# A change to a kernel

A Trainium2 kernel in Tile. Each change is traced through the code before it is run; then its result is given, and at the end why.

## The inputs

The reference program's inputs, by name, type and shape:

~~~text
x: float32 [32, 128, 128]
ctx_1024: float32 [32, 128, 128]
L0_attn_qn_w: float32 [128]
L0_attn_qn_b: float32 [128]
L0_attn_q_w: float32 [128, 128]
L0_attn_q_b: float32 [128]
L0_attn_kvn_w: float32 [128]
L0_attn_kvn_b: float32 [128]
L0_attn_kv_w: float32 [128, 256]
L0_attn_kv_b: float32 [256]
L0_attn_out_w: float32 [128, 128]
L0_attn_out_b: float32 [128]
L0_attn_ln_w: float32 [8]
L0_attn_ln_b: float32 [8]
L0_attn_rh_w: float32 [128, 1]
L0_attn_rh_b: float32 [1]
L0_xattn_w_kv: float32 [128, 2048]
L0_xattn_w_q: float32 [128, 1024]
L0_xattn_w_out1: float32 [1024, 128]
L0_xattn_w_out2: float32 [128, 128]
L0_xattn_gamma: float32 [128]
L0_ffn_router_weight: float32 [16, 128]
L0_ffn_e_bias: float32 [16]
L0_ffn_gate_w: float32 [16, 64, 128]
L0_ffn_up_w: float32 [16, 64, 128]
L0_ffn_down_w: float32 [16, 128, 64]
L0_ffn_sh_gate_w: float32 [128, 128]
L0_ffn_sh_up_w: float32 [128, 128]
L0_ffn_sh_down_w: float32 [128, 128]
L1_attn_w_qkv: float32 [384, 128]
L1_attn_w_out: float32 [128, 128]
L1_attn_sorf_signs: float32 [16, 4, 3, 64]
L1_attn_sorf_scales: float32 [16, 4, 64]
L1_xattn_w_q: float32 [128, 128]
L1_xattn_b_q: float32 [128]
L1_xattn_w_k: float32 [128, 128]
L1_xattn_b_k: float32 [128]
L1_xattn_w_v: float32 [128, 128]
L1_xattn_b_v: float32 [128]
L1_xattn_w_o: float32 [128, 128]
L1_xattn_b_o: float32 [128]
L1_ffn_gate_w: float32 [16, 128]
L1_ffn_expert_bias: float32 [16]
L1_ffn_w1: float32 [16, 128, 128]
L1_ffn_w2: float32 [16, 128, 128]
L1_ffn_w3: float32 [16, 128, 128]
L1_ffn_sw1: float32 [128, 128]
L1_ffn_sw2: float32 [128, 128]
L1_ffn_sw3: float32 [128, 128]
~~~

## The kernel

This version passes the check below. Parts that the changes do not touch are left out, as marked.

~~~python
from contextlib import ExitStack, contextmanager
import numpy as np
import concourse.bass as bass
import concourse.tile as tile
from concourse import mybir
from concourse._compat import with_exitstack
F32 = mybir.dt.float32
I32 = mybir.dt.int32
AF = mybir.ActivationFunctionType
ALU = mybir.AluOpType
AX = mybir.AxisListType
B, S, D = 32, 128, 128
T = B * S
GB = 4
GT = GB * S
NG = T // GT
NH, HD = 16, 8
XC, XD = 8, 64
E = 16
BIG = 1e30
def _constants():
# ... lines 22 to 47 left out
    pair, part = (p % HD) // 2, p % 2
# ... lines 49 to 57 left out
def _swap(w):
    return w.reshape(*w.shape[:-1], -1, 2)[..., ::-1].reshape(w.shape)
def _layout(i):
    col = lambda v: np.asarray(v).reshape(128, 1)
    rows = lambda v, n: np.broadcast_to(np.asarray(v).reshape(1, -1), (128, n))
    chunks = lambda w: w.reshape(-1, 128, w.shape[-1]).transpose(1, 0, 2).reshape(128, -1)
    i = {k: np.asarray(v) for k, v in i.items()}
    kvw, kvb = i["L0_attn_kv_w"], i["L0_attn_kv_b"]
    xkv = i["L0_xattn_w_kv"]
# ... lines 67 to 72 stand in the diff
            "qn_w": col(i["L0_attn_qn_w"]),
            "qn_b": col(i["L0_attn_qn_b"]),
            "kvn_w": col(i["L0_attn_kvn_w"]),
# ... lines 76 to 107 left out
            "tiles": rows(128 * np.arange(8, dtype=np.float32), 8),
# ... lines 109 to 130 left out
        "w0f": {
            "r": i["L0_ffn_router_weight"].T,
            "g": i["L0_ffn_gate_w"].reshape(1024, 128).T,
            "u": i["L0_ffn_up_w"].reshape(1024, 128).T,
            "d": chunks(i["L0_ffn_down_w"].transpose(0, 2, 1).reshape(1024, 128)),
# ... lines 136 to 141 stand in the diff
        "w1f": {
            "r": i["L1_ffn_gate_w"].T,
            "gud": np.stack(
# ... lines 145 to 156 left out
def _spans(pieces):
    out, at = {}, 0
# ... lines 159 to 163 left out
    def __init__(self, tile_, spans):
        self.tile, self.spans = tile_, spans
# ... lines 166 to 172 left out
def general_decoder(ctx: ExitStack, tc: tile.TileContext, ins, spans, out: bass.AP):
    nc = tc.nc
    res = ctx.enter_context(tc.tile_pool(name="res", bufs=1))
    st = ctx.enter_context(tc.tile_pool(name="st", bufs=4))
    psum = ctx.enter_context(tc.tile_pool(name="psum", bufs=1, space=bass.MemoryType.PSUM))
    def sm(shape, name):
        return psum.tile(shape, F32, name=name, tag="sm", bufs=3)
    def sc(shape, name):
        return psum.tile(shape, F32, name=name, tag="sc", bufs=5)
    mm = nc.tensor.matmul
    def load(name, eng, tag=None):
        n = ins[name].shape[1]
        t = res.tile([128, n], F32, name="in_" + name, tag=tag or name)
        eng.dma_start(out=t, in_=ins[name])
        return _Pieces(t, spans[name])
    x = [res.tile([128, GT], F32, name=f"x{g}") for g in range(NG)]
    cx = [res.tile([128, GT], F32, name=f"ctx{g}") for g in range(NG)]
# ... lines 190 to 192 left out
    K = load("const", nc.sync)
# ... lines 194 to 196 left out
    W0X = load("w0x", nc.sync, "wide")
    load_groups(cx, ins["ctx"], nc.sync)
    W0F = load("w0f", nc.sync)
    W1A = load("w1a", nc.sync)
    W1X = load("w1x", nc.sync)
    ident = K["ident"]
    ones = res.tile([128, 128], F32, name="ones")
# ... lines 204 to 209 left out
        tiles = [res.tile(shape, F32, name=f"{name}{k}") for k in range(n)]
        for t in tiles:
            fill(t)
        turn = [0]
# ... lines 214 to 229 left out
        for _ in range(3):
# ... lines 231 to 240 left out
        mm(pc, lhsT=K["center"], rhs=src, start=True, stop=True)
# ... lines 242 to 255 left out
        _, ve = variance(sq, GB, 1e-5)
# ... lines 257 to 262 left out
    def rep(ap, n, at):
        ap = ap.unsqueeze(at)
        shape = list(ap.shape)
        shape[at] = n
        return ap.to_broadcast(shape)
    def values8(src, w, b):
        pv = sm([128, NH, HD], "pval")
        mm(pv, lhsT=src[:, bass.ts(b, S)], rhs=w, start=True, stop=True)
# ... lines 271 to 275 left out
        mm(po, lhsT=w, rhs=aT, start=True, stop=True)
# ... lines 277 to 289 left out
    def grouped(head, per=GB):
        made = {}
        def get(u):
            for h in (u // per, (u + 1) // per):
                if h not in made and h < NG * GB // per:
                    made[h] = head(h)
            return made[u // per]
        return get
    def attention8(wk, head, w_v, bv, scale, finish):
        made, aTs = grouped(head), {}
# ... lines 300 to 347 left out
        wk = phase("l0a")
# ... lines 349 to 450 left out
        wk = phase("l0x")
# ... lines 452 to 485 left out
        made, aTs = grouped(head, HB), {}
        halves = [slice(64 * r, 64 * r + 64) for r in range(2)]
# ... lines 488 to 589 left out
    NBR = 8
    def pick(v, n, k, desc):
        m = v.shape[1]
        eq = st.tile([128, m, n], F32, name=f"eq{n}", bufs=2)
        top = st.tile([128, m], F32, name=f"top{n}", bufs=2)
        for _ in range(k):
            nc.vector.tensor_reduce(top, v, AX.X, ALU.max)
            nc.vector.tensor_tensor(eq, v, rep(top, n, 2), ALU.is_equal)
            nc.vector.tensor_tensor(eq, eq, rep(desc, m, 1), ALU.mult)
            nc.vector.tensor_reduce(top, eq, AX.X, ALU.max)
            nc.vector.tensor_tensor(eq, eq, rep(top, n, 2), ALU.is_equal)
            nc.vector.scalar_tensor_tensor(v, eq, -BIG, v, ALU.mult, ALU.add)
    def picked(v):
        nc.vector.tensor_scalar(v, v, -0.1 * BIG, None, ALU.is_lt)
# ... lines 604 to 609 left out
        pairs = wk.tile([128, NBR * 4, 6], F32, name="pairs", bufs=2)
        for d, at in ((1, 0), (2, 3), (3, 5)):
            w = 4 - d
            nc.vector.tensor_tensor(pairs[:, :, at : at + w], v4[:, :, 0:w], v4[:, :, d:4], ALU.add)
        gs = wk.tile([128, NBR, 4], F32, name="gs", bufs=2)
# ... lines 615 to 621 left out
        den = st.tile([128, NBR], F32, name="den")
# ... lines 623 to 637 left out
        top = st.tile([128, NBR], F32, name="rtop")
# ... lines 639 to 641 left out
        den = st.tile([128, NBR], F32, name="den")
# ... lines 643 to 648 left out
        wk = phase(tag)
        nch = E // per
# ... lines 651 to 653 left out
        hs = [wk.tile([128, GT], F32, name=f"hx{g}", bufs=1) for g in range(NG)]
# ... lines 655 to 689 left out
                sg = wk.tile([128, GT], F32, name="sg", bufs=3)
# ... lines 691 to 708 left out
        wk = phase("l1a")
# ... lines 710 to 714 left out
        mm(p1, lhsT=had, rhs=w1, start=True, stop=True)
# ... lines 716 to 718 left out
        mm(p2, lhsT=had[:, 0:NF], rhs=w2, start=True, stop=True)
# ... lines 720 to 786 left out
        wk = phase("l1x")
# ... lines 788 to 807 left out
    def phase(name):
        return phases[-1].enter_context(tc.tile_pool(name=name, bufs=2, reuse_waits="tile"))
# ... lines 810 to 824 left out
def fast_decoder(ctx: ExitStack, tc: tile.TileContext, ins, spans, out: bass.AP):
    nc = tc.nc
    res = ctx.enter_context(tc.tile_pool(name="res", bufs=1))
    st = ctx.enter_context(tc.tile_pool(name="st", bufs=4))
    edge = ctx.enter_context(tc.tile_pool(name="edge", bufs=1, reuse_waits="tile"))
# ... lines 830 to 834 left out
    sm, sc, sums, quad = (of_psum(tag) for tag in ("sm", "sc", "sums", "quad"))
    last = [None]
    def mm(*args, **kw):
        last[0] = nc.tensor.matmul(*args, **kw)
# ... lines 839 to 845 left out
    def load(name, eng, pool=None):
        n = ins[name].shape[1]
        t = (pool or res).tile([128, n], F32, name="in_" + name, bufs=1)
        eng.dma_start(out=t, in_=ins[name])
        return _Pieces(t, spans[name])
    x = [res.tile([128, GB, D], F32, name=f"x{g}") for g in range(NG)]
    cx = [res.tile([128, GT], F32, name=f"ctx{g}") for g in range(NG)]
# ... lines 853 to 857 left out
    K = load("few", nc.sync)
    F = load("fast", nc.sync, res0)
    ident = K["ident"]
    WIDE = ins["w0x"].shape[1] + ins["w0f"].shape[1]
    def load_wide(eng, *names):
        t = res.tile([128, WIDE], F32, name="wide")
        at, out = 0, []
# ... lines 865 to 872 left out
    (W0X, load_w0x), (W0F, load_w0f), _ = load_wide(nc.sync, "w0x", "w0f")
# ... lines 874 to 894 left out
    halves = {}
    for e in (-0.5, 0.5):
        halves[e] = res.tile([128, 1], F32, name=f"half{len(halves)}")
# ... lines 898 to 907 left out
        tiles = [pool.tile(shape, F32, name=f"{name}{k}", bufs=1) for k in range(n)]
        for t in tiles:
            fill(t)
        turn = [0]
# ... lines 912 to 930 left out
        for _ in range(3):
# ... lines 932 to 948 left out
        parts = st.tile([128, n, 6], F32, name=f"parts{n}")
# ... lines 950 to 955 left out
    def normed(wk, g, mv, r, n=None, second=nc.gpsimd):
        if n is None:
            n = wk.tile([128, GB, D], F32, name="xn", bufs=2)
# ... lines 959 to 965 left out
        pt = sm([128, GB, S], "pxn")
        for b in range(GB):
            nc.tensor.transpose(pt[:, b, :], n[:, b, :], ident)
        pt = pt.rearrange("p b s -> p (b s)")
# ... lines 970 to 987 left out
    def rep(ap, n, at):
        ap = ap.unsqueeze(at)
        shape = list(ap.shape)
        shape[at] = n
        return ap.to_broadcast(shape)
# ... lines 993 to 1008 left out
    def pieces(stage, k):
        made = stage(k)
        if made is not None:
            yield from made
    def steps(*stages, between=(), as_written=None, others=()):
# ... lines 1014 to 1023 left out
        def one(s):
# ... lines 1025 to 1040 left out
            for several in now:
                several = list(several)
# ... lines 1043 to 1056 left out
        for s in range(end if as_written is None else as_written):
            one(s)
        if as_written is not None:
            engines = {getattr(mybir.EngineType, name) for name in ("PE", "DVE", "Activation", "Pool", *others)}
            with tc.manual_schedule(engines=engines):
# ... lines 1062 to 1067 stand in the diff
        AT_BUFS = 2 if checked else 1
        spread = with_ones(wk, 3)
        def weights(u):
            g, b = divmod(u, GB)
            tok = bass.ts(b, S)
            v, qb, k = made[g]
# ... lines 1074 to 1080 left out
            for n in range(2):
                e.append(wk.tile([128, 8, S], F32, name="e", bufs=E_BUFS))
# ... lines 1083 to 1113 left out
        mm(p, lhsT=bv.to_broadcast([128, 128]), rhs=w, start=True, stop=True)
# ... lines 1115 to 1121 left out
        NQ = 3 * D + 1
        spare = wk.tile([128, 8, S], F32, name="e", bufs=E_BUFS).rearrange("p h s -> p (h s)")
        spare = spare[:, 0 : D + 2 * NQ]
# ... lines 1125 to 1127 left out
        raw = fused["w"]
# ... lines 1129 to 1133 left out
        mm(pw, lhsT=fused["center"], rhs=wf, start=True, stop=False)
# ... lines 1135 to 1138 left out
        share = wk.tile([128, 1], F32, name="share", bufs=1)
# ... lines 1140 to 1148 left out
        mm(pm, lhsT=halves[0.5].to_broadcast([128, 128]), rhs=most, start=True, stop=True)
# ... lines 1150 to 1152 left out
        factors, xn, hs, backs, ys, sqs, made = {}, {}, {}, {}, {}, {}, {}
# ... lines 1154 to 1241 left out
        stages = norms, scaled, biased, turn_in, project, head_means, head_squares, head_norms, turn
        return *stages, *attention8(wk, scale, made, F["o0"], False)
    def l0_xattn(wk):
        scale = float(XD**-0.5)
        HB = 2
        HT = HB * S
        halves = [slice(64 * r, 64 * r + 64) for r in range(2)]
        dram = ctx.enter_context(tc.tile_pool(name="l0xd", bufs=3, space=bass.MemoryType.DRAM))
        factors, xn, hs, made, es, vs, avs, recs, shares, o1s, outs = ({} for _ in range(11))
# ... lines 1251 to 1257 left out
        def project(name, w, some=range(0, XC, 2), early=False):
# ... lines 1259 to 1383 left out
    def first_layers(after):
        wk = phase("l0", attention_psum)
        norms, scaled, biased, turn_in, project, head_means, head_squares, head_norms, turn, *stages = l0_attn(wk, load_others)
        weights, average, finish = stages
# ... lines 1388 to 1391 left out
        first = lambda stage: lambda g: stage(wk, g)
# ... lines 1393 to 1401 left out
        steps(
# ... lines 1403 to 1431 left out
            between=[
# ... lines 1433 to 1445 left out
                (lambda _: choose(0, 5), 30, 1, 11),
                (filled, 17, 1, NT // 4),
            ],
# ... lines 1449 to 1473 stand in the diff
        pl = sm([128, 2 * S], "logits")
        for c, rows in enumerate(quarters):
            mm(pl[rows], lhsT=r, rhs=sources[c // 2][:, bass.ts(c % 2, 2 * S)], start=True, stop=True)
        t = wk.tile([128, GT], F32, name=name, bufs=2)[:, 0 : 2 * S]
        nc.scalar.copy(t, pl)
        pt = sm([128, 2, S], "plogits")
# ... lines 1480 to 1486 stand in the diff
        v = wk.tile([128, NBR, E], F32, name="v", bufs=1)
        nc.vector.tensor_tensor(v, s, rep(P["e_bias"], NBR, 1), ALU.add)
        yield
        v4 = v.rearrange("p b (q e) -> p (b q) e", e=4)
        pairs = wk.tile([128, NBR * 4, 6], F32, name="pairs", bufs=1)
        for d, at in ((1, 0), (2, 3), (3, 5)):
            w = 4 - d
            nc.vector.tensor_tensor(pairs[:, :, at : at + w], v4[:, :, 0:w], v4[:, :, d:4], ALU.add)
            yield
# ... lines 1496 to 1508 stand in the diff
        den = st.tile([128, NBR], F32, name="den")
        nc.vector.tensor_reduce(den, v, AX.X, ALU.add)
        yield
        nc.vector.tensor_scalar(den, den, 1e-20, None, ALU.add)
        yield
        nc.vector.reciprocal(den, den)
# ... lines 1515 to 1519 left out
    def greatest(v):
        t = st.tile([128, NBR, E], F32, name=f"eq{E}", bufs=2)
        best, same = t[:, :, 0:8], t[:, :, 8:12]
        for b in range(NBR):
            nc.vector.max(best[:, b], v[:, b])
            if b % 2:
                yield
        nc.vector.tensor_tensor(same, best[:, :, 0:4], best[:, :, 1:5], ALU.is_equal)
        some = off[:, 0 : 4 * NBR].rearrange("p (b k) -> p b k", k=4)
        nc.vector.tensor_tensor(some, some, same, ALU.add)
        yield
        return best
    def route_softmax(lg, wk):
# ... lines 1533 to 1538 left out
        best = yield from greatest(v)
# ... lines 1540 to 1545 left out
        top = st.tile([128, NBR], F32, name="rtop")
# ... lines 1547 to 1552 left out
        den = st.tile([128, NBR], F32, name="den")
        nc.vector.tensor_reduce(den, v, AX.X, ALU.add)
        yield
        nc.vector.reciprocal(den, den)
        yield
        comb = wk.tile([128, NBR, E], F32, name="comb", bufs=1)
# ... lines 1559 to 1565 stand in the diff
        groups = lambda n: range(n * NBR // GB, (n + 1) * NBR // GB)
        xn, hs, combs, choices, weights, shares = {}, {}, {}, {}, {}, {}
        def norm(wk, g):
            xn[g] = yield from norm_factors(g)
# ... lines 1570 to 1576 stand in the diff
            lg = logits(wk, W.wider("r", 32), [hs[g] for g in groups(n)], "xn")
            choices[n] = route(lg, n)
# ... lines 1579 to 1588 stand in the diff
            if n not in combs:
                choose(n)
            comb = combs.pop(n)
            pt = sm([128, S], "pct")
            nc.tensor.transpose(pt, comb.rearrange("p b e -> p (b e)"), ident)
            cT = wk.tile([128, GT], F32, name="xn", bufs=2)[:, 0:S]
            nc.scalar.copy(cT, pt)
            for i, g in enumerate(groups(n)):
                weights[g] = dram.tile([E, GT], F32, name="combined")
                dst = bass.AP(weights[g].tensor, weights[g].offset, [[S, GB], [GT, E], [1, S]])
                nc.sync.dma_start(out=dst, in_=cT[bass.ts(i, GB * E), :])
        def fetch(wk, g):
            cd = weights.pop(g)
            shares[g] = []
            for c in range(0, nch, NS):
                t = wk.tile([128, NS, GT], F32, name="share", bufs=16 // NS)
                shares[g].append(t)
                rows = 128 // per
# ... lines 1607 to 1702 stand in the diff
            self.pool_of_owners = wk
        def two_wide(self):
            return (t.rearrange("p (k b e) -> p k b e", k=4, e=E) for t in self.wide())
# ... lines 1706 to 1716 stand in the diff
            yield
            v = edge.tile([128, NBR, E], F32, name="v", bufs=1)
            nc.vector.tensor_tensor(v, s, rep(P["expert_bias"], NBR, 1), ALU.add)
            yield
            best = yield from greatest(v)
            ones, t = self.two_wide()
            self.ones[n] = ones, t
# ... lines 1724 to 1726 left out
            mask = self.masks[n] = by_rows.tile([128, NBR + 1, E], F32, name="mask", bufs=1)
# ... lines 1728 to 1730 left out
            raw = self.parts[n] = by_rows.tile([128, 4, NBR], F32, name="parts", bufs=len(SETS))
# ... lines 1732 to 1736 left out
            top = st.tile([128, NBR], F32, name="rtop")
# ... lines 1738 to 1742 left out
            den = st.tile([128, NBR], F32, name="den")
            nc.vector.tensor_reduce(den, by_batch, AX.X, ALU.add)
            nc.vector.reciprocal(den, den)
            yield
            nc.vector.tensor_tensor(raw, raw, rep(den, 4, 1), ALU.mult)
        def placed(self, n):
            mask, (ones, picked) = self.masks.pop(n), self.ones.pop(n)
            pp = sm([128, NBR + 1, E], "places")
# ... lines 1751 to 1757 stand in the diff
            tiles = by_rows.tile([128, E], F32, name="expert_tiles", bufs=1)
            small = self.square()
            t = small[:, :, 0:8]
            nc.vector.tensor_tensor(t, rep(pos[:, NBR], 8, 2), rep(self.C["tiles"], E, 1), ALU.is_gt)
            yield
            nc.vector.tensor_reduce(tiles, t, AX.X, ALU.add)
            yield
            ends = by_rows.tile([128, E], F32, name="expert_ends", bufs=1)
            t = small
            nc.vector.tensor_tensor(t, rep(K["desc16"], E, 1), rep(K["desc16"], E, 2), ALU.is_ge)
# ... lines 1768 to 1782 left out
            slots = by_rows.tile([128, 4, NBR], F32, name="slots", bufs=1)
# ... lines 1784 to 1797 left out
            of = self.of[n] = by_rows.tile([128, 1], F32, name="of", bufs=1)
            nc.vector.tensor_reduce(of, ends, AX.X, ALU.add)
            nc.vector.tensor_scalar(of, of, E - 1.0, None, ALU.min)
        def owned(self, n):
            pt = sm([1, S], "powner")
            nc.tensor.transpose(pt, self.of.pop(n), ident)
            self.owners[n] = self.pool_of_owners.tile([1, S], I32, name=f"owner{n}", bufs=1)
            nc.vector.tensor_copy(self.owners[n], pt)
        def way_out(self, n, some):
# ... lines 1807 to 1819 stand in the diff
        wk = phase(tag, mixture_psum)
        tables.later(wk)
        made = stages[-1]
        hs, choices, shares, NS = made["hs"], made["choices"], {}, made["NS"]
        xn, places, parts, owners = tables.xn, tables.places, tables.parts, tables.owners
        factors, held, ys, sgs, outs = ({} for _ in range(5))
        of_set = lambda n: range(n * NBR // GB, (n + 1) * NBR // GB)
        def norm(g):
            factors[g] = yield from norm_factors_by_vector(g)
        def scaled(g):
            xn[g] = wk.tile([128, GB, D], F32, name="xr", bufs=2)
            yield from normed(wk, g, *factors.pop(g), xn[g], nc.vector)
        def turn(g):
            hs[g] = wk.tile([128, GT], F32, name="hx", bufs=2)
# ... lines 1834 to 1836 left out
            t = wk.tile([128, NS, GT], F32, name="share", bufs=E // NS)
# ... lines 1838 to 1840 left out
        def routing(n):
            lg = logits(wk, W.wider("r", 32), [hs[g] for g in of_set(n)], "turned")
            choices[n] = tables.route(lg, n)
            next(choices[n])
        def chosen(n):
            yield from choices.pop(n)
# ... lines 1847 to 1855 left out
            xq = wk.tile([128, 4, D], F32, name="rows", bufs=3)
# ... lines 1857 to 1861 left out
                w = wk.tile([128, 3, S], F32, name="row_weights", bufs=12)
# ... lines 1863 to 1869 left out
        def rows_turned(n, q):
            xq, ws = held[n, q]
            pt = sm([128, 4, S], "prows")
            for j in range(4):
                nc.tensor.transpose(pt[:, j], xq[:, j], ident)
            h = wk.tile([128, 4, S], F32, name="hrows", bufs=2)
            nc.scalar.copy(h, pt)
            e = owner(n, 4 * q + 3, mybir.EngineType.Activation)
            here = W["gud"].rearrange("p (e f) -> p e f", e=E)[:, bass.ds(e, 1), :]
            nc.scalar.copy(ws[3].rearrange("p k f -> p (k f)"), here.rearrange("p e f -> p (e f)"))
            held[n, q] = h, ws
        def rows_up(n, q):
            h, ws = held[n, q]
            pg, pu = sc([128, 4, S], "pg"), sc([128, 4, S], "pu")
            for i, p in enumerate((pg, pu)):
                for j, w in enumerate(ws):
                    mm(p[:, j], lhsT=w[:, i], rhs=h[:, j], start=True, stop=True)
            sg = wk.tile([128, 4, S], F32, name="sgrows", bufs=2)
            nc.scalar.activation(sg, pg, AF.Silu)
            nc.vector.tensor_tensor(sg, sg, pu, ALU.mult)
            held[n, q] = sg, ws
        def rows_down(n, q):
            sg, ws = held.pop((n, q))
            py = sm([128, 4, D], "pyrows")
            for j, w in enumerate(ws):
                mm(py[:, j], lhsT=sg[:, j], rhs=w[:, 2], start=True, stop=True)
            y = wk.tile([128, 4, D], F32, name="yrows", bufs=2)
            nc.scalar.copy(y, py)
            nc.scalar.dma_start(out=four_tiles(rows_out[n], q), in_=y)
        def way_back(n, u):
            outs[n, u] = wk.tile([128, 4, D], F32, name="back", bufs=3)
            for k in range(4):
                nc.gpsimd.indirect_dma_start(
                    out=outs[n, u][:, k],
                    out_offset=None,
                    in_=rows_out[n],
                    in_offset=bass.IndirectOffsetOnAxis(ap=places[n][:, k, u : u + 1], axis=0),
                )
        def added(n, u):
            xb = x[n * NBR // GB + u // GB][:, u % GB, :]
            t = outs.pop((n, u))
            for k in range(4):
                nc.vector.scalar_tensor_tensor(xb, t[:, k], parts[n][:, k, u : u + 1], xb, ALU.mult, ALU.add)
# ... lines 1913 to 1919 left out
            sg = sgs[g, c] = wk.tile([128, GT], F32, name="sg", bufs=4)
# ... lines 1921 to 1936 left out
        dense = [(g, c) for g in range(NG) if g * GB // NBR not in SETS for c in range(E + 1)]
        alone = [(g, E) for g in range(NG) if g * GB // NBR in SETS]
# ... lines 1939 to 1945 left out
        END = NQ + Q + 1
# ... lines 1947 to 1955 left out
        waiting = []
        def ups(s):
            for item in at.get(s, ()):
                chunk_up(*item)
                waiting.append(item)
                yield
                if len(at[s]) > 1 and len(waiting) > 2:
                    chunk_down(*waiting.pop(0))
                    yield
        def downs(s):
            while len(waiting) > (2 if s < Q or END <= s < LAST - 3 else 0):
                chunk_down(*waiting.pop(0))
                yield
        def each(stage, keys):
            return lambda k: stage(*keys[k])
        def several(stage, keys):
            def run(_):
                for k in keys:
                    yield from pieces(stage, k)
            return run
# ... lines 1976 to 2240 left out
    mixture_psum = {"sm": 2, "sc": 4, "sums": 2}
    attention_psum = {"sm": 4, "quad": 1}
    E_BUFS = 6
    def phase(name, banks=plain_psum):
        kinds.clear()
        kinds.update(banks)
        space = bass.MemoryType.PSUM
        psums.append(
            phases[-1].enter_context(tc.tile_pool(name=name + "p", bufs=1, space=space, reuse_waits="tile"))
        )
        return phases[-1].enter_context(tc.tile_pool(name=name, bufs=2, reuse_waits="tile"))
    @contextmanager
    def scope():
        with ExitStack() as stack:
# ... lines 2255 to 2272 stand in the diff
        with scope():
# ... lines 2274 to 2291 stand in the diff
        last_layer("l1f", W1F, mixture1, of_expert, tables)
    bad = nc.values_load(
        flag[0:1, 0:1], min_val=0, max_val=1, skip_runtime_bounds_check_because="a comparison made it"
    )
    return bad
def tile_decoder(tc: tile.TileContext, ins, spans, out: bass.AP):
    bad = fast_decoder(tc, ins, spans, out)
    with tc.If(bad > 0):
        general_decoder(tc, ins, spans, out)
def kernel(**inputs):
    import concourse.bacc as _bacc
    from concourse.bass_utils import run_bass_kernel_spmd as _run
    pieces = {"const": _constants(), **_layout(inputs)}
# ... lines 2305 to 2320 left out
~~~

## The check

Each version is built for the chip and then run in the instruction-level simulator with its race detector on. The run must end, and the outputs must be finite and agree with the reference within bounds. A version can fail by a data race, a semaphore race, a deadlock, NaN or inf, wrong values, a read of memory that it has not written, or a refusal by the build. The simulator fills memory that was never written with NaN and refuses most reads of bytes that still belong to an earlier tile. Tile gives a tile its slot at its first write; tiles of one tag take their slots in the order in which the code first writes them, while other ready work may be reordered; a deadlock over slots is found when the kernel is built. The race detector takes semaphore waits and drains, with what follows from them, as order. Queue order serves between TensorE's matmuls and transposes, except in the row-tile case below; on another engine it does not order a compute instruction's write after an earlier compute instruction's read, whatever the distance. It also counts as data races, when nothing orders them, two engines on one PSUM bank and 32-partition quadrant, reads included; two matmuls from different row tiles of one tiling mode into one bank and quadrant; and two Pool instructions in which different Q7 cores both read or both write the same 16 partitions, the cores being counted from each operand's start partition. A wait on an engine's compute instruction covers its earlier compute instructions. Most reads of SBUF or PSUM bytes last written under another tensor's name are refused, padding included.

## Change 1, to the kernel above

~~~diff
--- before.py
+++ after.py
@@ -67,6 +67,8 @@
     qkv = i["L1_attn_w_qkv"].T
     q1, k1, v1 = qkv[:, :128], qkv[:, 128:256], qkv[:, 256:]
     signs, scales = i["L1_attn_sorf_signs"], i["L1_attn_sorf_scales"]
+    down = i["L0_ffn_down_w"].transpose(2, 0, 1)
+    twice = np.concatenate([down, down], 0)
     pad = lambda a: np.concatenate([a, np.zeros((128 - len(a), a.shape[1]), a.dtype)], 0)
     return {
         "par": {
@@ -136,6 +138,11 @@
             "sg": i["L0_ffn_sh_gate_w"].T,
             "su": i["L0_ffn_sh_up_w"].T,
             "sd": i["L0_ffn_sh_down_w"].T,
+        },
+        "w0e": {
+            "gud": np.concatenate(
+                [i["L0_ffn_gate_w"].transpose(2, 0, 1), i["L0_ffn_up_w"].transpose(2, 0, 1), twice], 2
+            ).reshape(128, -1),
         },
         "w1a": {"qs": _swap(q1), "ks": _swap(k1), "q": q1, "k": k1, "v": v1, "o": i["L1_attn_w_out"].T},
         "w1x": {n: i["L1_xattn_w_" + n].T for n in "qkvo"},
@@ -1062,6 +1069,8 @@
                 for s in range(as_written, end):
                     one(s)
     NU = NG * GB
+    before4 = res.tile([128, 4, 4], F32, name="before4")
+    nc.vector.tensor_tensor(before4, rep(K["desc4"], 4, 1), rep(K["desc4"], 4, 2), ALU.is_gt)
     quarters = [slice(32 * c, 32 * c + 32) for c in range(4)]
     def attention8(wk, scale, made, w, checked=True, sending=NG):
         aTs, recs, es = {}, {}, {}
@@ -1449,25 +1458,6 @@
             as_written=0,
         )
     NBR = 8
-    def pick(v, n, k, desc):
-        m = v.shape[1]
-        eq = st.tile([128, m, n], F32, name=f"eq{n}", bufs=2)
-        top = st.tile([128, m], F32, name=f"top{n}", bufs=2)
-        for _ in range(k):
-            nc.vector.tensor_reduce(top, v, AX.X, ALU.max)
-            yield
-            nc.vector.tensor_tensor(eq, v, rep(top, n, 2), ALU.is_equal)
-            yield
-            nc.vector.tensor_tensor(eq, eq, rep(desc, m, 1), ALU.mult)
-            yield
-            nc.vector.tensor_reduce(top, eq, AX.X, ALU.max)
-            yield
-            nc.vector.tensor_tensor(eq, eq, rep(top, n, 2), ALU.is_equal)
-            yield
-            nc.vector.scalar_tensor_tensor(v, eq, -BIG, v, ALU.mult, ALU.add)
-            yield
-    def picked(v):
-        nc.vector.tensor_scalar(v, v, -0.1 * BIG, None, ALU.is_lt)
     def by_chunk(s):
         return s.rearrange("p (c j) e -> p c j e", j=2)
     def logits(wk, r, sources, name):
@@ -1480,7 +1470,7 @@
         for j in range(2):
             nc.tensor.transpose(pt[:, j], t[:, bass.ts(j, S)], ident)
         return pt.rearrange("p j (c e) -> p c j e", c=4)[:, :, :, 0:E]
-    def route_groups(lg, wk):
+    def pick_groups(lg, wk):
         s = wk.tile([128, NBR, E], F32, name="s", bufs=1)
         nc.scalar.activation(by_chunk(s), lg, AF.Sigmoid)
         yield
@@ -1496,13 +1486,28 @@
         gs = wk.tile([128, NBR, 4], F32, name="gs", bufs=1)
         nc.vector.tensor_reduce(gs.rearrange("p b q -> p (b q)"), pairs, AX.X, ALU.max)
         yield
-        yield from pick(gs, 4, 2, K["desc4"])
-        picked(gs)
+        g_of, g_by = rep(gs, 4, 3), rep(gs, 4, 2)
+        more_ = pairs[:, :, 0:4].rearrange("p (b q) e -> p b q e", q=4)
+        same = st.tile([128, NBR, E], F32, name=f"eq{E}", bufs=2).rearrange("p b (q e) -> p b q e", e=4)
+        nc.vector.tensor_tensor(more_, g_by, g_of, ALU.is_gt)
+        yield
+        nc.vector.tensor_tensor(same, g_by, g_of, ALU.is_equal)
+        yield
+        nc.vector.tensor_tensor(same, same, rep(before4, NBR, 1), ALU.mult)
+        yield
+        nc.vector.tensor_tensor(more_, more_, same, ALU.add)
+        yield
+        nc.vector.tensor_reduce(gs, more_, AX.X, ALU.add)
+        yield
+        nc.vector.tensor_scalar(gs, gs, 1.5, None, ALU.is_lt)
         yield
         nc.vector.tensor_tensor(v4, v4, rep(gs.rearrange("p b q -> p (b q)"), 4, 2), ALU.mult)
         yield
-        yield from pick(v, E, 4, K["desc16"])
-        picked(v)
+        best = yield from greatest(v)
+        return s, v, best
+    def route_groups(lg, wk):
+        s, v, best = yield from pick_groups(lg, wk)
+        nc.vector.tensor_tensor(v, v, rep(best[:, :, 3], E, 2), ALU.is_ge)
         yield
         nc.vector.tensor_tensor(v, v, s, ALU.mult)
         yield
@@ -1559,7 +1564,7 @@
         nc.vector.tensor_tensor(comb, v, rep(den, E, 2), ALU.mult)
         yield
         return comb
-    def mixture(tag, W, route, per, last, weights_of, more={}, kept=lambda g: None):
+    def mixture(tag, W, route, per, more={}, kept=lambda g: None):
         nch = E // per
         NS = 4
         dram = ctx.enter_context(tc.tile_pool(name=tag + "d", bufs=4, space=bass.MemoryType.DRAM))
@@ -1570,7 +1575,7 @@
         def scaled(wk, g):
             xn[g] = yield from normed(wk, g, *xn[g], kept(g))
         def turn(wk, g):
-            pool, bufs = (edge, 2) if g in groups(0) else (wk, 5)
+            pool, bufs = (edge, 2) if g in groups(0) else (wk, 2)
             hs[g] = more[g] if g in more else pool.tile([128, GT], F32, name="hx", bufs=bufs)
             by_feature(xn.pop(g), hs[g])
         def routing(wk, n):
@@ -1579,10 +1584,11 @@
             choose(n, 1)
         def choose(n, some=-1):
             try:
-                while some:
+                while some and n in choices:
                     next(choices[n])
                     some -= 1
             except StopIteration as end:
+                del choices[n]
                 if end.value is not None:
                     combs[n] = end.value
         def send(wk, n):
@@ -1607,96 +1613,226 @@
                 for i in range(per):
                     src = bass.AP(cd.tensor, cd.offset + (c * per + i) * GT, [[0, rows], [per * GT, NS], [1, GT]])
                     nc.sync.dma_start(out=t[bass.ts(i, rows)], in_=src)
-        ys = {}
-        def experts(wk, u):
-            g, half = divmod(u, 2)
-            if half == 0:
+        made = {"hs": hs, "choices": choices, "weights": weights, "shares": shares, "NS": NS}
+        return norm, scaled, turn, routing, choose, send, fetch, made
+    def back_of(tables, rows, n, u, t):
+        for k in range(4):
+            nc.gpsimd.indirect_dma_start(
+                out=t[:, k],
+                out_offset=None,
+                in_=rows[n],
+                in_offset=bass.IndirectOffsetOnAxis(ap=tables.places[n][:, k, u : u + 1], axis=0),
+            )
+    def add_back(tables, n, u, t):
+        xb = x[n * NBR // GB + u // GB][:, u % GB, :]
+        for k in range(4):
+            nc.vector.scalar_tensor_tensor(xb, t[:, k], tables.parts[n][:, k, u : u + 1], xb, ALU.mult, ALU.add)
+    def middle_layer(tag, W, stages, weights_of, tables, more, rooms):
+        wk = phase(tag, mixture_psum)
+        tables.later(wk)
+        made = stages[-1]
+        norm, scaled, turn, routing, _, send, fetch = (lambda k, stage=stage: stage(wk, k) for stage in stages[:7])
+        choose = stages[4]
+        hs, choices, shares, NS = made["hs"], made["choices"], made["shares"], made["NS"]
+        held, ys, sgs, outs = ({} for _ in range(4))
+        nch = E // 2
+        halves = [slice(64 * r, 64 * r + 64) for r in range(2)]
+        also = [lambda k, stage=stage: stage(wk, k) for stage in more]
+        of_set = lambda n: range(n * NBR // GB, (n + 1) * NBR // GB)
+        def rows_of(n, q):
+            xq = wk.tile([128, 4, D], F32, name="rows", bufs=3)
+            nc.sync.dma_start(out=xq, in_=four_tiles(rows0_in[n], q))
+            every = ins["w0e"].rearrange("p (e f) -> p e f", e=E)
+            ws = []
+            for t in range(4 * q, 4 * q + 4):
+                e = nc.values_load(
+                    tables.owners[n][0:1, t : t + 1],
+                    (mybir.EngineType.SP,),
+                    min_val=0,
+                    max_val=E - 1,
+                    skip_runtime_bounds_check_because="a count of ends, limited",
+                )
+                w = wk.tile([128, 2, S], F32, name="row_weights", bufs=12)
+                src = every[:, bass.ds(e, 1), :].rearrange("p e f -> p (e f)")
+                nc.sync.dma_start(out=w.rearrange("p k f -> p (k f)"), in_=src)
+                ws.append(w)
+            held[n, q] = xq, ws
+        def rows_turned(n, q):
+            xq, ws = held[n, q]
+            pt = sm([128, 4, S], "prows")
+            for j in range(4):
+                nc.tensor.transpose(pt[:, j], xq[:, j], ident)
+            h = wk.tile([128, 4, S], F32, name="hrows", bufs=2)
+            nc.scalar.copy(h, pt)
+            held[n, q] = h, ws
+        def rows_up(n, q):
+            h, ws = held[n, q]
+            p = sc([128, 2, 2, S], "pgu")
+            for pair in range(2):
+                for i in range(2):
+                    for r, rows in enumerate(halves):
+                        j = 2 * pair + r
+                        mm(p[rows, i, pair], lhsT=ws[j][:, 0, bass.ts(i, 64)], rhs=h[:, j], start=True, stop=True)
+            sg = wk.tile([128, 2, S], F32, name="sgrows", bufs=2)
+            nc.scalar.activation(sg, p[:, 0], AF.Silu)
+            nc.vector.tensor_tensor(sg, sg, p[:, 1], ALU.mult)
+            held[n, q] = sg, ws
+        def rows_down(n, q):
+            sg, ws = held.pop((n, q))
+            py = [sc([128, 2, D], "pyrows") for _ in halves]
+            for pair in range(2):
+                for r, rows in enumerate(halves):
+                    j = 2 * pair + r
+                    mm(py[r][:, pair], lhsT=sg[rows, pair], rhs=ws[j][rows, 1], start=True, stop=True)
+            y = wk.tile([128, 4, D], F32, name="yrows", bufs=2)
+            for r in range(2):
+                nc.scalar.copy(y[:, r::2], py[r])
+            nc.scalar.dma_start(out=four_tiles(rows0_out[n], q), in_=y)
+        def way_back(n, u):
+            outs[n, u] = rooms[u % 2]
+            back_of(tables, rows0_out, n, u, outs[n, u])
+        def added(n, u):
+            add_back(tables, n, u, outs.pop((n, u)))
+        def chunk_up(g, c):
+            if g not in ys:
                 ys[g] = sums([128, GT], "y")
-            y, h = ys[g], hs[g]
-            for c in range(nch // 2) if half == 0 else range(nch // 2, nch + 1):
-                wg, wu, wd = weights_of(c) if c < nch else (W["sg"], W["su"], W["sd"])
-                pg = sc([128, GT], "pg")
-                mm(pg, lhsT=wg, rhs=h, start=True, stop=True)
-                pu = sc([128, GT], "pu")
-                mm(pu, lhsT=wu, rhs=h, start=True, stop=True)
-                sg = wk.tile([128, GT], F32, name="sg", bufs=4)
-                nc.scalar.activation(sg, pg, AF.Silu)
-                nc.vector.tensor_tensor(sg, sg, pu, ALU.mult)
-                if c < nch:
-                    nc.vector.tensor_tensor(sg, sg, shares[g][c // NS][:, c % NS], ALU.mult)
-                mm(y, lhsT=wd, rhs=sg, start=(c == 0), stop=(c == nch and not last))
-            if half == 0:
-                return
-            t = wk.tile([128, GT], F32, name="y", bufs=2)
-            if last:
-                for b in range(GB):
-                    mm(y[:, bass.ts(b, S)], lhsT=x[g][:, b, :], rhs=ident, start=False, stop=(b == GB - 1))
-                nc.scalar.copy(t, y)
-                nc.scalar.dma_start(out=out[:, bass.ts(g, GT)], in_=t)
-                return
-            nc.scalar.copy(t, y)
+            wg, wu, _ = weights_of(c) if c < nch else (W["sg"], W["su"], None)
+            pg, pu = sc([128, GT], "pg"), sc([128, GT], "pu")
+            for p, w in ((pg, wg), (pu, wu)):
+                mm(p, lhsT=w, rhs=hs[g], start=True, stop=True)
+            sg = sgs[g, c] = wk.tile([128, GT], F32, name="sg", bufs=4)
+            nc.scalar.activation(sg, pg, AF.Silu)
+            nc.vector.tensor_tensor(sg, sg, pu, ALU.mult)
+            if c < nch:
+                nc.vector.tensor_tensor(sg, sg, shares[g][c // NS][:, c % NS], ALU.mult)
+        def chunk_down(g, c):
+            wd = W["sd"] if c == nch else tuple(weights_of(c))[2]
+            first = c == 0 or g * GB // NBR in SETS0
+            mm(ys[g], lhsT=wd, rhs=sgs.pop((g, c)), start=first, stop=(c == nch))
+            if c == nch:
+                done.append(g)
+        def turned_back(g):
+            t = wk.tile([128, GT], F32, name="y", bufs=1)
+            nc.scalar.copy(t, ys.pop(g))
             pt = sm([128, GB, D], "pyt")
             for b in range(GB):
                 nc.tensor.transpose(pt[:, b, :], t[:, bass.ts(b, S)], ident)
             nc.vector.tensor_tensor(x[g], x[g], pt, ALU.add)
-        made = {"hs": hs, "choices": choices, "weights": weights, "NS": NS}
-        return norm, scaled, turn, routing, choose, send, fetch, experts, made
-    def mixture_layer(tag, stages, more=()):
-        wk = phase(tag, mixture_psum)
-        norm, scaled, turn, routing, _, send, fetch, experts = (
-            lambda k, stage=stage: stage(wk, k) for stage in stages[:8]
-        )
-        R = NBR // GB
-        NR = NG // R
-        also = [lambda k, stage=stage: stage(wk, k) for stage in more]
-        def groups(*several):
-            def run(n):
-                for g in range(n * R, (n + 1) * R):
-                    for stage in several:
-                        yield from pieces(stage, g)
+        dense = [(g, c) for g in range(NG) if g * GB // NBR not in SETS0 for c in range(nch + 1)]
+        alone = [(g, nch) for g in range(NG) if g * GB // NBR in SETS0]
+        quads = [(n, q) for n in SETS0 for q in range(QUADS)]
+        NQ = len(quads)
+        Q = 13
+        at, todo = {}, dense + alone
+        s = 0
+        while todo:
+            at[s] = [todo.pop(0) for _ in range(min(len(todo), 1 if Q <= s < Q + NQ else 2))]
+            s += 1
+        LAST = max(s + 1, Q + NQ + 1)
+        waiting, done = [], []
+        def ups(s):
+            for item in at.get(s, ()):
+                chunk_up(*item)
+                waiting.append(item)
+                yield
+                if len(waiting) > 2:
+                    chunk_down(*waiting.pop(0))
+                    yield
+        def downs(s):
+            while len(waiting) > (2 if s < LAST - 2 else 0):
+                chunk_down(*waiting.pop(0))
+                yield
+        def ends(s):
+            while done:
+                turned_back(done.pop(0))
+                yield
+        def each(stage, keys):
+            return lambda k: stage(*keys[k])
+        def several(stage, keys):
+            def run(_):
+                for k in keys:
+                    yield from pieces(stage, k)
             return run
+        def chosen(n, some):
+            while some and n in choices:
+                choose(n, 1)
+                some -= 1
+                yield
+        n1, n2, n3 = 1, 3, 2
+        once = lambda stage, k, s: (lambda _: stage(k), s, 1, 1)
+        to_send = lambda n: [(n, [(u, k) for k in range(4)]) for u in range(NBR)]
+        batches = lambda n: [(n, u) for u in range(NBR)]
+        norm_, scaled_, turn_ = ({n: several(stage, of_set(n)) for n in (1, 2, 3)} for stage in (norm, scaled, turn))
+        routing_ = {n: (lambda _, n=n: routing(n)) for n in (1, 2, 3)}
+        some_of = lambda n, some: (lambda k: chosen(n, some[k]))
         steps(
-            (lambda _: groups(norm, scaled)(1), 0, 1, 1),
-            (lambda n: groups(norm, scaled)(n + 2), 2, 4, NR - 2),
-            (also[0], 10, 1, 1),
-            (fetch, 0, 1, 1),
-            (lambda _: groups(turn)(1), 0, 1, 1),
-            (also[5], 18, 1, 1),
-            (also[4], 14, 1, 1),
-            (lambda n: groups(turn)(n + 2), 2, 4, NR - 2),
-            (lambda n: fetch(2 * n + 3), 4, 4, NR - 1),
-            (lambda n: routing(n + 1), 0, 4, NR - 1),
-            (lambda _: fetch(1), 2, 1, 1),
-            (lambda n: send(n + 1), 3, 4, NR - 1),
-            (lambda n: stages[4](n + 1), 0, 4, NR - 1),
-            (experts, 0, 1, 2 * NG),
-            (lambda n: fetch(2 * n + 2), 3, 4, NR - 1),
-            (also[1], 10, 1, 1),
-            (also[3], 13, 1, 1),
-            (also[2], 11, 1, 1),
+            once(fetch, 0, 0),
+            once(fetch, 1, 2),
+            once(fetch, 4, 7),
+            once(fetch, 5, 9),
+            once(fetch, 6, 13),
+            once(fetch, 7, 18),
+            (turn_[n1], 0, 1, 1, norm_[n1], scaled_[n1]),
+            (turn_[n2], 4, 1, 1, norm_[n2], scaled_[n2]),
+            (turn_[n3], 2, 1, 1, norm_[n3], scaled_[n3]),
+            (routing_[n1], 0, 1, 1),
+            (routing_[n2], 6, 1, 1),
+            (routing_[n3], 3, 1, 1),
+            once(send, n3, 6),
+            once(send, n2, 9),
+            once(tables.owned, n1, 4),
+            (each(rows_turned, quads), Q, 1, NQ),
+            (ups, 0, 1, LAST),
+            (each(rows_down, quads), Q + 1, 1, NQ),
+            (downs, 0, 1, LAST),
+            (each(rows_up, quads), Q, 1, NQ),
+            (ends, 0, 1, LAST + 1),
+            (also[0], 14, 1, 1),
+            (also[5], 22, 1, 1),
+            (also[4], 18, 1, 1),
+            (also[3], 17, 1, 1),
+            (also[1], 14, 1, 1),
+            (also[2], 15, 1, 1),
+            between=[
+                (norm_[n1], 0, 1, 1),
+                (scaled_[n1], 0, 1, 1),
+                (some_of(n1, (14, 14, -1)), 0, 1, 3, routing_[n1]),
+                once(tables.placed, n1, 3),
+                (each(tables.way_out, to_send(n1)), 3, 1, NBR),
+                (norm_[n2], 2, 1, 1),
+                (scaled_[n2], 3, 1, 1),
+                (norm_[n3], 1, 1, 1),
+                (scaled_[n3], 2, 1, 1),
+                (some_of(n2, (10, 10, -1)), 6, 1, 3, routing_[n2]),
+                (some_of(n3, (10, 10, -1)), 3, 1, 3, routing_[n3]),
+                (each(rows_of, quads), Q - 1, 1, NQ),
+                (each(way_back, batches(n1)), Q + QUADS + 2, 1, NBR),
+                (each(added, batches(n1)), Q + QUADS + 3, 1, NBR),
+            ],
+            as_written=0,
+            others=("SP",),
         )
     SETS = (0, 2, 3)
     NT = 4 * NBR + E
     QUADS = NT // 4 - 1
     in_dram = ctx.enter_context(tc.tile_pool(name="tables", bufs=1, space=bass.MemoryType.DRAM))
+    SETS0 = (1,)
     rows_in, rows_out = (
         {n: in_dram.tile([NT * S, D], F32, name=f"{name}{n}") for n in SETS} for name in ("rows_in", "rows_out")
+    )
+    rows0_in, rows0_out = (
+        {n: in_dram.tile([NT * S, D], F32, name=f"{name}{n}") for n in SETS0} for name in ("rows0_in", "rows0_out")
     )
     def four_tiles(t, q):
         return t[bass.ts(q, 4 * S), :].rearrange("(p t) f -> p t f", t=4)
     def filled(q):
-        for n in SETS:
-            nc.sync.dma_start(out=four_tiles((rows_in if q < QUADS else rows_out)[n], q), in_=rep(ident, 4, 1))
+        for t in (rows0_in if q < QUADS else rows0_out, rows_in if q < QUADS else rows_out):
+            for n in t:
+                nc.sync.dma_start(out=four_tiles(t[n], q), in_=rep(ident, 4, 1))
     class Tables:
-        def __init__(self, spare, C):
-            self.C = C
+        def __init__(self, C, homes, rows, wide, thin, pool):
+            self.C, self.homes, self.rows, self.wide, self.thin, self.pool_of_owners = C, homes, rows, wide, thin, pool
             self.xn, self.ones, self.masks, self.parts, self.places, self.of, self.owners = ({} for _ in range(7))
-            self.one = by_rows.tile([128, 1], F32, name="one")
-            nc.vector.memset(self.one, 1.0)
-            self.spare = spare[:, 0 : NBR * D].rearrange("p (g b f) -> p g b f", b=GB, f=D)
-            self.wide = lambda: [cx[i] for i in (2, 3)]
-            self.thin = lambda: cx[4][:, 0 : E * E]
-            self.pool_of_owners = by_rows
         def later(self, wk):
             self.wide = lambda: [wk.tile([128, 4 * NBR * E], F32, name=f"wide{i}", bufs=1) for i in range(2)]
             self.thin = lambda: wk.tile([128, E * E], F32, name="thin", bufs=1)
@@ -1706,11 +1842,31 @@
         def square(self):
             return self.thin().rearrange("p (a b) -> p a b", b=E)
         def kept(self, g):
-            if g < 2:
-                self.xn[g] = self.spare[:, g]
-            elif g * GB // NBR in SETS:
-                self.xn[g] = cx[g - 2].rearrange("p (b f) -> p b f", f=D)
+            if g in self.homes:
+                self.xn[g] = self.homes[g]
             return self.xn.get(g)
+        def route_groups(self, lg, n, wk):
+            ones, t = self.two_wide()
+            self.ones[n] = ones, t
+            s, v, best = yield from pick_groups(lg, wk)
+            for k in range(4):
+                nc.vector.tensor_tensor(ones[:, k], v, rep(best[:, :, k], E, 2), ALU.is_equal)
+                yield
+            mask = self.masks[n] = by_rows.tile([128, NBR + 1, E], F32, name="mask", bufs=1)
+            nc.vector.memset(mask[:, NBR], 0.0)
+            nc.vector.tensor_tensor(mask[:, 0:NBR], v, rep(best[:, :, 3], E, 2), ALU.is_ge)
+            yield
+            raw = self.parts[n] = by_rows.tile([128, 4, NBR], F32, name="parts", bufs=len(SETS))
+            nc.vector.tensor_tensor(t, ones, rep(s, 4, 1), ALU.mult)
+            yield
+            nc.vector.tensor_reduce(raw, t, AX.X, ALU.add)
+            yield
+            den = st.tile([128, NBR], F32, name="den")
+            nc.vector.tensor_reduce(den, raw.rearrange("p k b -> p b k"), AX.X, ALU.add)
+            nc.vector.tensor_scalar(den, den, 1e-20, None, ALU.add)
+            nc.vector.reciprocal(den, den)
+            yield
+            nc.vector.scalar_tensor_tensor(raw, raw, 2.5, rep(den, 4, 1), ALU.mult, ALU.mult)
         def route(self, lg, n):
             s = edge.tile([128, NBR, E], F32, name="s", bufs=1)
             nc.vector.tensor_copy(by_chunk(s), lg)
@@ -1751,7 +1907,7 @@
             mm(pp, lhsT=self.C["below"], rhs=mask, start=True, stop=False)
             for b in range(NBR):
                 rhs = rep(mask[:, b], NBR - b, 1)
-                mm(pp[:, b + 1 :], lhsT=self.one.to_broadcast([128, 128]), rhs=rhs, start=False, stop=(b == NBR - 1))
+                mm(pp[:, b + 1 :], lhsT=one.to_broadcast([128, 128]), rhs=rhs, start=False, stop=(b == NBR - 1))
             pos = by_rows.tile([128, NBR + 1, E], F32, name="pos", bufs=1)
             nc.vector.tensor_copy(pos, pp)
             yield
@@ -1807,13 +1963,14 @@
             for u, k in some:
                 b, g = u % GB, n * NBR // GB + u // GB
                 sent = nc.gpsimd.indirect_dma_start(
-                    out=rows_in[n],
+                    out=self.rows[n],
                     out_offset=bass.IndirectOffsetOnAxis(ap=self.places[n][:, k, u : u + 1], axis=0),
                     in_=self.xn[g][:, b],
                     in_offset=None,
                 )
-                tc.declare_no_dep(sent.ins, group=f"rows{n}", reason="rows of different places")
-                tc.add_to_no_dep_group(f"rows{n}", sent.ins)
+                of_rows = f"{self.rows[n].tensor.name}"
+                tc.declare_no_dep(sent.ins, group=of_rows, reason="rows of different places")
+                tc.add_to_no_dep_group(of_rows, sent.ins)
                 nc.gpsimd.nop()
                 yield
     def last_layer(tag, W, stages, of_expert, tables):
@@ -2255,18 +2412,24 @@
             phases.append(stack)
             yield stack
     flag = res.tile([1, 1], I32, name="flag")
+    homes0 = {g: W0X.tile[:, bass.ts(g - 2, GT)].rearrange("p (b f) -> p b f", b=GB) for g in range(2, 6)}
+    tables0 = Tables(None, homes0, rows0_in, None, None, None)
     mixture0 = mixture(
         "l0f",
         W0F,
-        lambda lg, _: route_groups(lg, edge),
+        lambda lg, n: tables0.route_groups(lg, n, edge) if n in SETS0 else route_groups(lg, edge),
         2,
-        False,
-        lambda c: (W0F[k][:, bass.ts(c, 128)] for k in "gud"),
+        {g: W0X.tile[:, bass.ts(g + 2, GT)] for g in range(2, 6)},
+        tables0.kept,
     )
     with scope():
         first_layers(mixture0)
     first_only.close()
     by_rows = ctx.enter_context(tc.tile_pool(name="by_rows", bufs=1, reuse_waits="tile"))
+    C = load("last", nc.sync, by_rows)
+    one = by_rows.tile([128, 1], F32, name="one")
+    nc.vector.memset(one, 1.0)
+    tables0.C = C
     with tc.tile_pool(name="l1early", bufs=1, reuse_waits="tile") as early:
         late = []
         W1A, W1X, L = (load(name, nc.sync, early) for name in ("w1a", "w1x", "later"))
@@ -2274,18 +2437,24 @@
             stages = []
             def l1_setup(_, k):
                 stages.extend(l1_attn(early, late))
-            mixture_layer(
+            middle_layer(
                 "l0f",
+                W0F,
                 mixture0,
+                lambda c: (W0F[k][:, bass.ts(c, 128)] for k in "gud"),
+                tables0,
                 (l1_setup, *(lambda _, k, i=i: stages[i](k) for i in range(5))),
+                (homes0[2], homes0[3]),
             )
         (W1F, load_w1f), spare = load_wide(nc.sync, "w1f")
         load_w1f()
-        C = load("last", nc.sync, by_rows)
-        tables = Tables(spare, C)
+        spare = spare[:, 0 : NBR * D].rearrange("p (g b f) -> p g b f", b=GB, f=D)
+        homes = {0: spare[:, 0], 1: spare[:, 1]}
+        homes.update((g, cx[g - 2].rearrange("p (b f) -> p b f", f=D)) for g in range(4, NG))
+        tables = Tables(C, homes, rows_in, lambda: [cx[2], cx[3]], lambda: cx[4][:, 0 : E * E], by_rows)
         of_expert = lambda c: (W1F["gud"][:, bass.ts(3 * c + i, 128)] for i in range(3))
         route = lambda lg, n: tables.route(lg, n) if n in SETS else route_softmax(lg, edge)
-        mixture1 = mixture("l1f", W1F, route, 1, True, of_expert, {2: cx[0], 3: cx[1], 4: cx[4], 5: cx[5]}, tables.kept)
+        mixture1 = mixture("l1f", W1F, route, 1, {2: cx[0], 3: cx[1], 4: cx[4], 5: cx[5]}, tables.kept)
         with scope():
             second_layers(stages, early, late, mixture1, tables)
     with scope():
~~~

### Trace

1. Hunks in order.
- `_layout`: `down`, `twice`, and a new DRAM input `w0e` with piece `gud`.
- `fast_decoder`: `before4` [128,4,4] in `res`, written by VectorE from `K["desc4"]`.
- `pick`/`picked` removed. `pick_groups` ranks the groups through `pairs` and the `eq16` tag. `route_groups` thresholds with `best[:, :, 3]`.
- `mixture`: `experts` removed, `hx` bufs 5 to 2, `choose` guarded by `n in choices`, `made` gains `shares`.
- `back_of`, `add_back` and `middle_layer` added: tags `rows`, `row_weights`, `hrows`, `sgrows`, `yrows`, `sg`, `y`; PSUM `sm`, `sc`, `sums`; and a schedule that fixes SP order too.
- `SETS0`, `rows0_in`, `rows0_out`, `filled`. `Tables` now takes homes, rows and pools, and gains `route_groups`.
- End: `homes0` and `more` in `W0X.tile`, `C` and `one` loaded earlier, new calls.

2. `w0e` shapes. `g` uses `reshape(1024, 128)`, so gate and up are (16, 64, 128), and `transpose(2,0,1)` gives [128,16,64]. `down` is [64,16,128], and `twice` is [128,16,128]. Joined on axis 2, that is 256 columns per expert, 4096 in all. `w` is [128,2,S]: `[:,0,0:64]` gate, `[:,0,64:128]` up, `[:,1]` down on both halves. This matches the readers in `rows_up` and `rows_down`.

3. Does `rows_up` break a bank rule? `p` is 2·2·128·4 = 2048 bytes, one bank. Outputs at `p[rows, i, pair]` start at partition 0 or 64 and contract all 128 rows, so these are column tiles on disjoint quadrants, which may share a bank. Each is its own `start=True, stop=True` group, and `start` clears bits, not data. Closed.

4. Does `rows_down` put two row tiles in one bank? `sg[rows, pair]` and `ws[j][rows, 1]` start together at 0 or 64, with K=64. `py = [sc(...) for _ in halves]` gives each row tile its own PSUM tile. The Trainium skill (PSUM) warns of different row tiles in one bank and quadrant; here the banks differ. Closed.

5. Does `choose` end properly? On StopIteration it deletes `choices[n]`, stores the value and leaves the loop; later calls see `n in choices` false. `tables0.route_groups` returns None, so no comb is made for n=1, and only sets 2 and 3 are sent here. Its `two_wide` needs `self.wide`, which `tables.later(wk)` sets before `routing_[1]` runs. Closed.

6. Ranking. `more_` counts the groups that are greater, plus ties put first by `before4`. `is_lt 1.5` keeps ranks 0 and 1, the two best groups. `pairs` was already reduced into `gs` before `more_` overwrites it. Closed.

7. The chunk schedule, by hand. `nch = 8`, so each dense group has 9 items. `dense` holds g = 0,1,4,5,6,7, and `alone` holds g = 2,3. `NT` = 48 and `QUADS` = 11, so `NQ` = 11 with `Q` = 13. Steps 0 to 12 take two items (0 to 25), and steps 13 to 23 take one each (26 to 36).
- g0: items 0-8, with c=7 at step 3.
- g1: items 9-17, with c=7 (item 16) at step 8.
- g4: items 18-26, with c=7 (item 25) at step 12.
- g5: items 27-35, with c=0 at step 14, c=3 at step 17, c=4 (item 31) at step 18 and c=7 (item 34) at step 21.
- g6 starts at item 36, step 23.

8. The `share` slots. `fetch` loops `range(0, nch, NS)` = 0, 4, so each group takes two tiles of `bufs=16 // NS` = 4 slots.
- fetch(0) at 0 takes a, b; fetch(1) at 2 takes c, d.
- fetch(4) at 7 takes a, b, last read at step 3.
- fetch(5) at 9 takes c, d, last read at step 8.
- fetch(6) at 13 takes a, b, last read at step 12.
- fetch(7) at 18: its first tile takes c, whose last read is step 17. Its second needs d, which holds g5's chunks 4 to 7, read at steps 18, 19, 20 and 21. Slots a and b hold g6, unread until step 23.
So the second tile's first write waits for a VectorE multiply at step 21, written later than the fetch.

9. Is that only a stall? It would be if SP had nothing the other engines need in between. The fetch is `nc.sync.dma_start`, on SP. The call passes `others=("SP",)` and `as_written=0`, so `manual_schedule` covers SP, PE, DVE, Activation and Pool for every step. SP also carries `(each(rows_of, quads), Q - 1, 1, NQ)`, which puts `rows_of(7)` at step 19, after fetch(7) at step 18 whatever the order inside a step. Its `rows` loads cannot pass the blocked fetch.

10. Closing the chain. `(each(rows_turned, quads), Q, 1, NQ)` puts `rows_turned(7)` at step 20. Its PE transposes read the `xq` that `rows_of(7)` loads. At step 21 `chunk_up(5, 7)` issues its matmuls on PE behind those transposes. The VectorE multiply `shares[g][c // NS][:, c % NS]` with c=7 needs those matmuls through `pg` and `pu`.
- SP: `rows_of(7)` is behind fetch(7)'s second tile.
- fetch(7)'s second tile waits for the step-21 multiply.
- The multiply waits for PE at step 21, behind the step-20 transposes.
- The transposes wait for `rows_of(7)`.
That is a cycle. Could `rows_of(7)` be loaded ahead? `held[n, q]` is first filled only by `rows_of`, once per key. Could another share slot be free? Step 8 shows none.

11. Remaining places. `homes0` and `more` take columns 0 to 4095 of `W0X.tile`; the lines fixing the width of `w0x` and its sharing with `W0F` are left out, so an overlap with live weights stays open. `hx` in `wk` holds only g 6 and 7, which fits two slots. `weights` tiles in DRAM are sent at 6 and 9, before fetches at 7 and 13. The pool total cannot be formed.

12. Weighing. The slot cycle follows from printed numbers and from the fixed order of SP and PE, and holds on every run. A slot deadlock is found when the kernel is built, before any value is computed. Possible weight overlap would show only in the simulator. The forecast is a deadlock over the `share` slots, reached at fetch(7).

Verdict before the run: it deadlocks (chance of passing: 9 in 100).

### Result

The version deadlocked.

~~~text
DeadlockException: Deadlock detected!
Tile wide_7977 (needed by I-7978, InstDMACopy from kernel.py::877) is waiting for a slot of tag 'wide' (without tag= or offset=, a tile's tag is its name) of pool 'res' (bufs=1); all of that tag's slots are held by wide_90.
Tile share_7236 (needed by I-7237, InstDMACopy from kernel.py::1615) is waiting for a slot of tag 'share' (without tag= or offset=, a tile's tag is its name) of pool 'l0f' (bufs=4); all of that tag's slots are held by share_6716, share_6862, share_6865, share_7233.
If the tiles on a line above must be live at the same time, raise bufs= for their tag or give some of them another tag.
  line 2486, in kernel: with tile.TileContext(nc) as tc:
~~~

## Trying a fix

Steps 8 to 10 found this. `share_7236` is fetch(7)'s second tile; its first is `share_7233`, g6 holds `share_6862` and `share_6865`, and `share_6716` holds g5's chunks 4 to 7. `wide_7977`, waiting for `wide_90`, likely follows. The fetch must come after step 21.

~~~diff
--- before.py
+++ after.py
@@ -1772,5 +1772,5 @@
             once(fetch, 5, 9),
             once(fetch, 6, 13),
-            once(fetch, 7, 18),
+            once(fetch, 7, 23),
             (turn_[n1], 0, 1, 1, norm_[n1], scaled_[n1]),
             (turn_[n2], 4, 1, 1, norm_[n2], scaled_[n2]),
~~~

At step 23 the multiply of g5's last chunk, step 21, lies behind, and so does the last `rows_of`, step 22, so SP blocks nothing that the multiply needs. Item 45, g7's first chunk, comes at step 28, after the fetch. The other fetches already follow their last readers. No tile is added. A fault that the build hid, in values, unread memory or a race on the left-out lines, remains the main risk. Chance of passing: 77 in 100.

The patched version passed the check.

The pass confirms that moving `once(fetch, 7, 18)` to step 23 closes the slot cycle and that no later fault appears in the check; the patched version was not run on a chip. `wide_7977` went with the same edit, as the try held likely. The patch cures the fault. It gives up lead: five steps remain between the fetch and step 28, where ten stood. Step 22 would already follow the last read. The try's "must come after step 21" is stricter than the printed lines require: at step 21 the fetch would wait for a multiply written later, but `rows_of(8)`, the last `rows_of` which that multiply needs, is ahead on SP at step 20, so by those lines it would be a wait and no cycle. Also, g5's last chunk is c=8, at step 22, which reads no `share` tile; the multiply at step 21 is that of c=7.

## Why change 1 failed

A tile may wait for a slot only if neither what frees the slot nor anything which that depends on lies behind the wait on a queue of fixed order. The message gives the first half, all slots held; the fixed order of SP comes from `others=("SP",)` with `as_written=0`.

Before the change, the `steps` call in `mixture_layer` passed no `as_written`, so the printed code did not enter `manual_schedule` there, and that call had no `rows_of`.

On a chip. The build stops while the instructions are being ordered, so no program exists and nothing reaches a chip.

On a chip. The build stops while the instructions are being ordered, so no program exists and nothing reaches a chip.

The trace in hindsight. The forecast was right. Steps 7 and 8 decided it by counting g5's chunk 7 at step 21 against fetch(7) at 18, and steps 9 and 10 closed the cycle through `rows_of(7)` and the step-20 transposes. Step 11 left open whether columns of `W0X.tile` overlap live weights; the patched version keeps those columns and its outputs agree with the reference within bounds. The pool total is settled likewise: the patched version builds with the same tiles.

To carry over. When a change places prefetches by step number on a queue whose order is fixed, count for each the step of the last read of the tile whose slot it takes. If that read comes later, check whether the same queue carries, behind the prefetch, anything that read depends on.
